# Zero fill of the unused partition halves of the key buffers kA and kB: split between GpSimd and VectorE, with one semaphore per buffer parity

A Trainium2 kernel in raw Bass, reviewed for correctness before it was run.

## The reference

~~~python
import numpy as np
import jax
import jax.numpy as jnp
def _softmax(x, axis=-1):
    return jax.nn.softmax(x, axis=axis)
def _gelu(x):
    return jax.nn.gelu(x, approximate=True)
def _silu(x):
    return jax.nn.silu(x)
def _sigmoid(x):
    return jax.nn.sigmoid(x)
def _layernorm(x, axis=-1, eps=1e-05):
    m = jnp.mean(x, axis=axis, keepdims=True)
    v = jnp.var(x, axis=axis, keepdims=True)
    return (x - m) / jnp.sqrt(v + eps)
def _scatter_add(tgt, idx, src, axis=0):
    return tgt.at[idx].add(src)
def _segment_sum(src, seg, n):
    return jax.ops.segment_sum(src, seg, n)
kernel_name = 'mk_lm_tower_d1_tok_ids768_r4_87e100'
def setup_inputs(seed: int=0):
    np.random.seed(seed)
    _w = jnp.asarray
    def _rec_inputs():
        import jax
        import jax.numpy as jnp
        _rk = jax.random.key(seed)
        x = jax.random.randint(jax.random.fold_in(_rk, 1), (8, 1024), 0, 31999, jnp.int32)
        mask_BS_i2_0 = jnp.where(jnp.ones((8, 1024), dtype=bool), 2, 0).astype(jnp.int32)
        return (x, mask_BS_i2_0)
    x, mask_BS_i2_0 = _rec_inputs()
    def _L0_tok_setup():
        import jax, jax.numpy as jnp
        import numpy as np
        VOCAB = 8000
        DIM = 192
        BATCH = 8
        SEQ = 512
        def _sinusoidal_pos(seq_len, dim):
            pos = jnp.arange(seq_len, dtype=jnp.float32)[:, None]
            ids = jnp.arange(dim, dtype=jnp.float32)[None, :]
            even_exp = jnp.floor(ids / 2.0) * 2.0 / dim
            angle = pos / jnp.power(10000.0, even_exp)
            return jnp.where(jnp.arange(dim) % 2 == 0, jnp.sin(angle), jnp.cos(angle))
        key = jax.random.key(seed)
        k1, k2, k3, k4 = jax.random.split(key, 4)
        input_tensor = jax.random.randint(k1, (BATCH, SEQ), 0, VOCAB)
        segment_label = jax.random.randint(k2, (BATCH, SEQ), 0, 3)
        token_table = jax.random.normal(k3, (VOCAB, DIM), dtype=jnp.float32) * 0.02
        segm_table = jax.random.normal(k4, (3, DIM), dtype=jnp.float32) * 0.02
        token_table = token_table.at[0].set(0.0)
        segm_table = segm_table.at[0].set(0.0)
        return {'input_tensor': input_tensor, 'segment_label': segment_label, 'token_table': token_table, 'segm_table': segm_table}
    _L0_tok_all = _L0_tok_setup()
    _L0_tok_in = {k: v for k, v in _L0_tok_all.items() if k in ('token_table', 'segm_table')}
    del _L0_tok_all
    def _L0_attn_setup():
        import jax, jax.numpy as jnp
        import numpy as np
        B, N, C = (8, 256, 192)
        H = 12
        D = C // H
        SCALE = D ** (-0.5)
        EPS = 1e-05
        def _layer_norm(x):
            mean = x.mean(-1, keepdims=True)
            var = ((x - mean) ** 2).mean(-1, keepdims=True)
            return (x - mean) / jnp.sqrt(var + EPS)
        key = jax.random.key(seed)
        k1, k2, k3 = jax.random.split(key, 3)
        x = jax.random.normal(k1, (B, N, C), dtype=jnp.float32)
        qkv_weight = jax.random.normal(k2, (3 * C, C), dtype=jnp.float32) * C ** (-0.5)
        proj_weight = jax.random.normal(k3, (C, C), dtype=jnp.float32) * C ** (-0.5)
        return {'x': x, 'qkv_weight': qkv_weight, 'proj_weight': proj_weight}
    _L0_attn_all = _L0_attn_setup()
    _L0_attn_in = {k: v for k, v in _L0_attn_all.items() if k in ('qkv_weight', 'proj_weight')}
    del _L0_attn_all
    def _L0_ffn_setup():
        import jax, jax.numpy as jnp
        import numpy as np
        QN, QP = (-8, 7)
        def round_pass(x):
            return x + jax.lax.stop_gradient(jnp.round(x) - x)
        def _quant_act(x, alpha_a):
            a = alpha_a.mean()
            return round_pass(jnp.clip(x / a, QN, QP))
        def _quant_w(w, alpha_w):
            return round_pass(jnp.clip(w / alpha_w[:, None], QN, QP))
        key = jax.random.key(seed)
        ks = jax.random.split(key, 9)
        B, S, D, H = (16, 256, 192, 768)
        def unif(k, shape):
            return jax.random.uniform(k, shape, jnp.float32, 0.02, 0.1)
        return {'x0': jax.random.normal(ks[0], (B, S, D), jnp.float32), 'w1': jax.random.normal(ks[1], (H, D), jnp.float32) * 0.02, 'b1': jax.random.normal(ks[2], (H,), jnp.float32) * 0.02, 'alpha_w1': unif(ks[3], (H,)), 'alpha_a1': unif(ks[4], (D,)), 'w2': jax.random.normal(ks[5], (D, H), jnp.float32) * 0.02, 'b2': jax.random.normal(ks[6], (D,), jnp.float32) * 0.02, 'alpha_w2': unif(ks[7], (D,)), 'alpha_a2': unif(ks[8], (H,))}
    _L0_ffn_all = _L0_ffn_setup()
    _L0_ffn_in = {k: v for k, v in _L0_ffn_all.items() if k in ('w1', 'b1', 'alpha_w1', 'alpha_a1', 'w2', 'b2', 'alpha_w2', 'alpha_a2')}
    del _L0_ffn_all
    return {'x': x, 'mask_BS_i2_0': mask_BS_i2_0, 'L0_tok_token_table': _L0_tok_in['token_table'], 'L0_tok_segm_table': _L0_tok_in['segm_table'], 'L0_attn_qkv_weight': _L0_attn_in['qkv_weight'], 'L0_attn_proj_weight': _L0_attn_in['proj_weight'], 'L0_ffn_w1': _L0_ffn_in['w1'], 'L0_ffn_b1': _L0_ffn_in['b1'], 'L0_ffn_alpha_w1': _L0_ffn_in['alpha_w1'], 'L0_ffn_alpha_a1': _L0_ffn_in['alpha_a1'], 'L0_ffn_w2': _L0_ffn_in['w2'], 'L0_ffn_b2': _L0_ffn_in['b2'], 'L0_ffn_alpha_w2': _L0_ffn_in['alpha_w2'], 'L0_ffn_alpha_a2': _L0_ffn_in['alpha_a2']}
def reference(x, mask_BS_i2_0, L0_tok_token_table, L0_tok_segm_table, L0_attn_qkv_weight, L0_attn_proj_weight, L0_ffn_w1, L0_ffn_b1, L0_ffn_alpha_w1, L0_ffn_alpha_a1, L0_ffn_w2, L0_ffn_b2, L0_ffn_alpha_w2, L0_ffn_alpha_a2):
    import jax
    import jax.numpy as jnp
    def _L0_tok_ref(input_tensor, segment_label, token_table, segm_table):
        import jax, jax.numpy as jnp
        import numpy as np
        VOCAB = 8000
        DIM = 192
        BATCH = 8
        SEQ = 512
        def _sinusoidal_pos(seq_len, dim):
            pos = jnp.arange(seq_len, dtype=jnp.float32)[:, None]
            ids = jnp.arange(dim, dtype=jnp.float32)[None, :]
            even_exp = jnp.floor(ids / 2.0) * 2.0 / dim
            angle = pos / jnp.power(10000.0, even_exp)
            return jnp.where(jnp.arange(dim) % 2 == 0, jnp.sin(angle), jnp.cos(angle))
        batch, seq = input_tensor.shape
        pos = _sinusoidal_pos(seq, token_table.shape[1])
        tokens_embed = token_table[input_tensor]
        segments_embed = segm_table[segment_label]
        return segments_embed + pos[None, :, :] + tokens_embed
    def _L0_attn_ref(x, qkv_weight, proj_weight):
        import jax, jax.numpy as jnp
        import numpy as np
        B, N, C = (8, 256, 192)
        H = 12
        D = C // H
        SCALE = D ** (-0.5)
        EPS = 1e-05
        def _layer_norm(x):
            mean = x.mean(-1, keepdims=True)
            var = ((x - mean) ** 2).mean(-1, keepdims=True)
            return (x - mean) / jnp.sqrt(var + EPS)
        Bx, Nx, Cx = x.shape
        qkv = x @ qkv_weight.T
        qkv = qkv.reshape(Bx, Nx, 3, H, D).transpose(2, 0, 3, 1, 4)
        q, k, v = (qkv[0], qkv[1], qkv[2])
        q = _layer_norm(q) * SCALE
        k = _layer_norm(k)
        attn = jnp.einsum('bhnd,bhmd->bhnm', q, k)
        attn = jax.nn.softmax(attn, axis=-1)
        out = jnp.einsum('bhnm,bhmd->bhnd', attn, v)
        out = out.transpose(0, 2, 1, 3).reshape(Bx, Nx, Cx)
        return out @ proj_weight.T
    def _L0_ffn_ref(x0, w1, b1, alpha_w1, alpha_a1, w2, b2, alpha_w2, alpha_a2):
        import jax, jax.numpy as jnp
        import numpy as np
        QN, QP = (-8, 7)
        def round_pass(x):
            return x + jax.lax.stop_gradient(jnp.round(x) - x)
        def _quant_act(x, alpha_a):
            a = alpha_a.mean()
            return round_pass(jnp.clip(x / a, QN, QP))
        def _quant_w(w, alpha_w):
            return round_pass(jnp.clip(w / alpha_w[:, None], QN, QP))
        xq = _quant_act(x0, alpha_a1)
        wq1 = _quant_w(w1, alpha_w1)
        x1 = jnp.einsum('bsd,hd->bsh', xq, wq1)
        x1 = x1 * alpha_w1 * alpha_a1.mean() + b1
        x1 = jax.nn.gelu(x1, approximate=False)
        x1 = jnp.clip(x1, -10.0, 10.0)
        hq = _quant_act(x1, alpha_a2)
        wq2 = _quant_w(w2, alpha_w2)
        x2 = jnp.einsum('bsh,dh->bsd', hq, wq2)
        x2 = x2 * alpha_w2 * alpha_a2.mean() + b2
        return x2
    h = _L0_tok_ref(x, mask_BS_i2_0, L0_tok_token_table, L0_tok_segm_table)
    h = h + _L0_attn_ref(_layernorm(h, axis=-1), L0_attn_qkv_weight, L0_attn_proj_weight)
    h = h + _L0_ffn_ref(_layernorm(h, axis=-1), L0_ffn_w1, L0_ffn_b1, L0_ffn_alpha_w1, L0_ffn_alpha_a1, L0_ffn_w2, L0_ffn_b2, L0_ffn_alpha_w2, L0_ffn_alpha_a2)
    return h
_drawn_inputs = setup_inputs
def setup_inputs(seed=0):
    import zlib
    import numpy as np
    out = dict(_drawn_inputs(seed))
    spreads = {}
    factors = {'L0_ffn_b1': 5.012,
     'L0_ffn_alpha_a2': 64.0,
     'L0_ffn_alpha_w1': 2.802,
     'L0_ffn_alpha_w2': 3.183}
    for name, (base, spread) in spreads.items():
        noise = np.random.default_rng([zlib.crc32(name.encode()), seed]).standard_normal(out[name].shape)
        drawn = base * np.exp(spread * noise) if base else spread * noise
        out[name] = jnp.asarray(drawn.astype(out[name].dtype))
    for name, factor in factors.items():
        out[name] = (out[name] * factor).astype(out[name].dtype)
    return out
~~~

## The kernel before

This version passed the check below.

Parts that the change does not touch are left out, as marked.

~~~python
from contextlib import ExitStack
import concourse.bass as bass
from concourse import mybir
F32 = mybir.dt.float32
F16 = mybir.dt.float16
BF16 = mybir.dt.bfloat16
I32 = mybir.dt.int32
ALU = mybir.AluOpType
ACT = mybir.ActivationFunctionType
X = mybir.AxisListType.X
P = 128
B, SEQ = 8, 1024
C = 192
H, D = 12, 16
HID = 768
TB = SEQ // P
TH = TB // 2
NQ = TH * P
HALVES = 2 * B
KC = C // 2
HB = HID // P
KP = 2 * C // P
WB = 3 * C // KC
GH = 4
HG = H // GH
VE = D + 1
VW = H * VE + 2 * D - VE
GROUPS = 2 * H
UNITS = HG * TB
EPS = 1e-5
QN, QP = -8.0, 7.0
GELU_CLIP = 10.0
ROUND = 1.5 * 2.0 ** 23
MAGIC = float(0x5F3759DF)
QK_SCALE = 64.0
H_SCALE = 1024.0
W_TOP = 8192.0
SCORE_SCALE = D ** -0.5 / QK_SCALE ** 2
PLAN = """
; Y0
Y1 ; Y2 w0
Y3 F0 ; F1
F2 ; F3 G0
G1 P0 ; G2
G3 H0 ; H1
H2 ; H3 l0
W0 W1 W2 ;
W3 W4 W5 ; R0 m0 N0
;
;
; I0 I1
I2 I3 A0 ; A1 A2
A3 ; B0 X0 X1 B1 X2 X3 r0 B2 X4 X5 r1 B3 C0 C1 C2 C3 r2 r3 S0 n0 n1
;
;
; x0
; D0
E0 n2 ; D1
x1 E1 n3 ;
; D2
E2 x2 ; D3
E3 x3 x4 x5 ;
"""
JOB_KINDS = "ABCDEFGHIWXY"
UNIT_WORK = [[[(w[0], int(w[1])) for w in half.split()] for half in line.split(";")]
             for line in PLAN.strip().split("\n")]
UNIT_WORK += [[[], []]] * (UNITS - len(UNIT_WORK))
JOBS = [w for unit in UNIT_WORK for part in unit for w in part if w[0] in JOB_KINDS]
X_UNIT = next(u for u, unit in enumerate(UNIT_WORK) if ("X", 0) in unit[0] + unit[1])
FIRST_PLAN = """
P0 R0 N0 A0 A1 A2 A3 v0 P0' R0' N0' B0 B1 r0 B2 r1 B3 r2 C0 C1 r3 C2 C3 S0
A0' A1' A2' A3' B0' B1' n0 n1 r0' r1' D0 E0 n2 B2' D1 E1 n3 B3' r2' C0' D2 E2 r3' D3 E3 S0'
n0' n1' C1' C2' C3' D0' E0' n2' D1' E1' n3' D2' E2' D3' E3'
"""
FIRST_WORK = [(w[0], int(w[1]), -1 if w[2:] else -2) for w in FIRST_PLAN.split()]
FIRST_GATHERED = range(3, 4)
GATHERED_BEFORE = {0: range(4, 8)}
GATHERED_AFTER = {0: range(8, 12), 1: range(12, HALVES)}
BANKS = 3
IN_TURN = [w for w in JOBS if w[0] not in "XB"]
LAG = {**dict.fromkeys("PNABCDE", 2), **dict.fromkeys("FGHIX", -1), "Y": -2, "W": 0}
PER_HALF = {**dict.fromkeys("ABCDEFGHIY", TH), **dict.fromkeys("XW", HB)}
def job_half(kind, s):
    return s + LAG[kind]
def job_runs(kind, s0):
    return s0 == 0 if kind == "W" else 0 <= job_half(kind, s0) < HALVES
def bank_of(job, s0):
    kind, t = job
    if s0 < 0:
        return jobs_of(s0).index((job, s0)) % BANKS
    return {"X": t % 2, "B": 2}[kind] if kind in "XB" else IN_TURN.index(job) % BANKS
def jobs_of(s0):
    if s0 < 0:
# ... lines 94 to 104 left out
def copied_by_act(kind, part, s0):
    return s0 < 0 and (kind in "ABCD" or (kind, part) == ("E", 1))
def layer(nc, x_tok, x_seg, tok_table, seg_table, w_qkv, w_proj, w1, b1, aw1, aa1, w2, b2, aw2, aa2,
          pos, out):
    ctx = ExitStack()
    with ctx:
        def sb(name, shape, dt=F32):
            return ctx.enter_context(nc.sbuf_tensor(name, shape, dt))
        def sem(name):
            return ctx.enter_context(nc.semaphore(name))
        h_all = sb("h_all", [P, B * TB * C])
        probs = sb("probs", [P, 2, GH, NQ])
        qT = sb("qT", [P, 2, H // 2, SEQ], F16)
        kA = sb("kA", [P, 2, H // 2, SEQ], F16)
        kB = sb("kB", [P, 2, H // 2, SEQ], F16)
        v_sb = sb("v_sb", [P, 2, TB, VW])
        o_nat = sb("o_nat", [P, TH, C])
# ... lines 122 to 138 left out
        def qk_at(half0, t):
            at = (half0 * TH + t) * 2 * C
            return start_f[:, at:at + 2 * C] if half0 < 2 else qk[t]
        def squares_at(half0, t):
            at = (2 * TH + t % 2) * 2 * C
            return start_f[:, at:at + 2 * C] if half0 < 2 else sq[:, t % 2]
        xq = sq[:, 1].bitcast(BF16).rearrange("p (t c) -> p t c", c=C)
        stack_f = stack[:].rearrange("p s n h a d -> p (s n h a d)")
# ... lines 147 to 151 left out
        vn, rn, wn = (sb(n, [P, 2, TH]) for n in ("vn", "rn", "wn"))
        vq, rq, wq_ = (sb(n, [P, TH, GROUPS]) for n in ("vq", "rq", "wq_"))
        ra2 = sb("ra2", [P, TH])
        rsum = sb("rsum", [P, H])
        gate_sb = sb("gate_sb", [P, 1])
        wh, wl = sb("wh", [P, KP, 3 * C], F16), sb("wl", [P, KP - 1, 3 * C], F16)
        wmean = sb("wmean", [P, KP, GROUPS])
        w_top, w_exp, w_scale, w_back = (sb(n, [P, 1]) for n in ("w_top", "w_exp", "w_scale", "w_back"))
        wpT = sb("wpT", [KC, 2, C])
        w1T = sb("w1T", [KC, 2, HID], BF16)
        w2T = sb("w2T", [P, HB, C], BF16)
        a1, ia1, a2, ia2 = (sb(n, [P, 1]) for n in ("a1", "ia1", "a2", "ia2"))
        bound, qlo, qhi = (sb(n, [P, 1]) for n in ("bound", "qlo", "qhi"))
        aw1_sb, iaw1, s1_sb, b1_sb = (sb(n, [P, HB]) for n in ("aw1_sb", "iaw1", "s1_sb", "b1_sb"))
        aw2c, iaw2 = sb("aw2c", [KC, 2]), sb("iaw2", [KC, 2])
        s2_row, b2_row = sb("s2_row", [P, C]), sb("b2_row", [P, C])
        ident = sb("ident", [P, P])
        ident_h = sb("ident_h", [P, P], F16)
        ident_b = sb("ident_b", [P, P], BF16)
        idx = sb("idx", [P, 2, B * TB], I32)
        wq_nat = start_f[0:KC, 0:2 * WB * C].rearrange("p (r c) -> p r c", c=2 * C)
        wp_nat = start_f[0:KC, 2 * WB * C:(2 * WB + 2) * C].rearrange("p (r c) -> p r c", c=C)
        aa1_in = start_f[:, (2 * WB + 2) * C:(2 * WB + 3) * C]
        aa2_in = start_f[:, (2 * WB + 3) * C:(2 * WB + 3) * C + HID]
        wT = qT[:].rearrange("p b i n -> p (b i n)").bitcast(F32)[:, 0:KP * 3 * C].rearrange("p (m c) -> p m c", m=KP)
        top_in = hq[0:KC].rearrange("p j n -> p (j n)").bitcast(F32)
        row_top, row_low, top_row = top_in[:, 0:WB], top_in[:, WB:2 * WB], top_in[:, 2 * WB:2 * WB + P]
        hq_f = hq[:].rearrange("p j n -> p (j n)").bitcast(F32)
        idx_in, idx_f = (hq_f[:, n * 2 * B * TB:(n + 1) * 2 * B * TB].rearrange("p (w b j) -> p w b j", w=2, b=B)
                         for n in (2, 3))
        idx_in = idx_in.bitcast(I32)
        qT_f = qT[:].rearrange("p b i n -> p (b i n)").bitcast(F32)[:, H // 4 * SEQ:H // 2 * SEQ]
        w1_nat = qT_f[:, 0:HB * C].rearrange("p (j c) -> p j c", c=C)
        w2_nat = qT_f[0:KC, HB * C:HB * C + 2 * HID].rearrange("p (r h) -> p r h", h=HID)
        ps_s = ctx.enter_context(nc.psum_tensor("ps_s", [P, GH, NQ], F32))
        ps_o = ctx.enter_context(nc.psum_tensor("ps_o", [P, NQ], F32))
        ps_j = ctx.enter_context(nc.psum_tensor("ps_j", [P, BANKS, 512], F32))
        idx_loaded, w_loaded, aw_loaded = sem("idx_loaded"), sem("w_loaded"), sem("aw_loaded")
        pos_loaded, ffn_loaded = sem("pos_loaded"), sem("ffn_loaded")
        seg_added, tok_added = ([sem(f"{n}{i}") for i in range(2)] for n in ("seg_added", "tok_added"))
        idx_ready, ident_ready, filled = sem("idx_ready"), sem("ident_ready"), sem("filled")
        pool_step, dve_step = sem("pool_step"), sem("dve_step")
        weights_ready = sem("weights_ready")
        top_ready, top_mm = sem("top_ready"), sem("top_mm")
        ones_written, ffn_quantised = sem("ones_written"), sem("ffn_quantised")
        hn_ready, stack_ready, xq_ready, hq_ready = (
            sem(n) for n in ("hn_ready", "stack_ready", "xq_ready", "hq_ready"))
        scores_mm, exp_done, heads_mm, heads_out = (
            sem(n) for n in ("scores_mm", "exp_done", "heads_mm", "heads_out"))
        squared, summed, high_ready = sem("squared"), sem("summed"), sem("high_ready")
        out_ready, stored = sem("out_ready"), sem("stored")
        job_mm = {k: sem(f"{k}_mm") for k in PER_HALF}
        job_out = {k: sem(f"{k}_out") for k in PER_HALF}
        E_odd_out = sem("E_odd_out")
        def out_sems(kind):
            return [job_out["E"], E_odd_out] if kind == "E" else [job_out[kind]]
        def nth(half, t, per):
            return half * per + (t + 1)
        def h_tile(half, t):
            return h_all[:, bass.ds(half * (TH * C) + t * C, C)]
        def bank(job, s0):
            return ps_j[:, bank_of(job, s0), :]
        def bank16(job, s0, dt):
            return bank(job, s0).bitcast(dt)
        def attends(s0):
            return 0 <= s0 < HALVES
        def copies(s0, s, kind, t):
            if kind not in "ABCDEGI":
                return []
            half0 = job_half(kind, s0)
            tile, par = half0 % 2 * TH + t, half0 // 2 % 2
            ps, ps16 = bank((kind, t), s0), bank16((kind, t), s0, BF16 if kind == "I" else F16)
            three = lambda a: a[:, 0:KP * P].rearrange("p (m n) -> p m n", m=KP)
            two = lambda a: a[0:KC, 0:2 * P].rearrange("p (k n) -> p k n", k=2)
            six = lambda a: a[:, 0:H // 2 * P].rearrange("p (i n) -> p i n", n=P)
            here = slice(tile * P, (tile + 1) * P)
            if kind == "A":
                return [(hT[:, t], three(ps16))]
            if kind == "G":
                return [(oT[0:KC, t], two(ps))]
            if kind == "B":
                return [(qk_at(half0, t), ps[:, 0:2 * C])]
            if kind == "C":
                return [(v_sb[:, par, tile, 0:H * VE].rearrange("p (h e) -> p h e", e=VE)[:, :, 0:D],
                         ps[:, 0:C].rearrange("p (h d) -> p h d", d=D))]
            if kind == "D":
                return [(qT[:, par, :, here], six(ps16))]
            if kind == "E":
                return [(kA[0:P // 2, par, :, here], six(ps16[0:P // 2])),
                        (kB[P // 2:P, par, :, here], six(ps16[P // 2:P]))]
            if kind == "I":
                return [(xqT[:, :, t * P:(t + 1) * P], two(ps16))]
# ... lines 244 to 258 left out
        def _(sp):
            sp.dma_start(idx_in[:, 0], x_tok.rearrange("b (p j) -> p b j", j=TB)).then_inc(idx_loaded, 16)
            sp.dma_start(idx_in[:, 1], x_seg.rearrange("b (p j) -> p b j", j=TB)).then_inc(idx_loaded, 16)
            pos_v = pos.rearrange("(p j) c -> p (j c)", j=TB)
            def load_pos(b):
                sp.dma_start(h_all[:, b * TB * C:(b + 1) * TB * C], pos_v).then_inc(pos_loaded, 16)
                sp.wait_ge(pos_loaded, 16 * (b + 1))
            load_pos(0)
            for n in range(2):
                sp.dma_start(wq_nat[:, :, n * C:(n + 1) * C],
                             w_qkv.rearrange("(r p) c -> p r c", p=KC)).then_inc(w_loaded, 16)
            sp.dma_start(wp_nat, w_proj.rearrange("(r p) c -> p r c", p=KC)).then_inc(w_loaded, 16)
            sp.dma_start(w1_nat, w1.rearrange("(p j) c -> p j c", j=HB)).then_inc(ffn_loaded, 16)
            sp.dma_start(w2_nat, w2.rearrange("(p r) h -> p r h", r=2)).then_inc(ffn_loaded, 16)
            for b in range(1, B):
                load_pos(b)
            def one(s0, s, b):
                if not job_runs("Y", s0):
                    return
                y = job_half("Y", s)
                sp.wait_ge(out_ready, nth(y, 0, 1))
                sp.dma_start(out_rows[:, bass.ds(b - 1, 1), s0 % 2 * TH * C:(s0 % 2 + 1) * TH * C],
                             h_all[:, bass.ds(y * (TH * C), TH * C)]).then_inc(stored, 16)
            out_rows = out.rearrange("b (p j) c -> p b (j c)", j=TB)
            halfsteps(sp, one)
            sp.wait_ge(stored, 16 * HALVES)
        @block.gpsimd
        def _(pool):
            def gather(table, which, half, done):
                for j in range(TH):
                    t = half * TH + j
                    nc.gpsimd.indirect_dma_start(
                        out=h_all[:, t * C:(t + 1) * C], out_offset=None, in_=table,
                        in_offset=bass.IndirectOffsetOnAxis(ap=idx[:, which, t:t + 1], axis=0),
                        compute_op=ALU.add).then_inc(done, 16)
            for m in (ident, ident_h, ident_b):
                nc.gpsimd.memset(m[:], 0.0).then_inc(pool_step, 1)
            for n, m in enumerate((ident, ident_h, ident_b)):
                pool.wait_ge(pool_step, n + 1)
                nc.gpsimd.affine_select(out=m[:], in_=m[:], compare_op=ALU.not_equal, fill=1.0, base=0,
                                        pattern=[[-1, P]], channel_multiplier=1).then_inc(ident_ready, 1)
            def fill(n, dst):
                if n == 0:
                    pool.wait_ge(ident_ready, 3)
                else:
                    pool.wait_ge(filled, n)
                nc.gpsimd.memset(dst.bitcast(F32), 0.0).then_inc(filled, 1)
            def zero_parts(b):
                fill(2 * b, kA[P // 2:P, b])
                fill(2 * b + 1, kB[0:P // 2, b])
            def add_segments(half):
                pool.wait_ge(pos_loaded, 16 * (half // 2 + 1))
                gather(seg_table, 1, half, seg_added[half % 2])
            def add_tokens(half):
                pool.wait_ge(seg_added[half % 2], 16 * TH * (half // 2 + 1))
                if half >= 2:
                    pool.wait_ge(tok_added[half % 2], 16 * TH * (half // 2))
                gather(tok_table, 0, half, tok_added[half % 2])
            pool.wait_ge(idx_ready, 1)
            for half in range(2):
                add_segments(half)
            pool.wait_ge(idx_ready, 2)
            for half in range(2):
                add_tokens(half)
            add_segments(2)
            for b in range(2):
                zero_parts(b)
            add_tokens(2)
            def gather_halves(halves):
                if halves:
                    add_segments(halves[0])
                for half in halves:
                    if half + 1 in halves:
                        add_segments(half + 1)
                    add_tokens(half)
            gather_halves(FIRST_GATHERED)
            def square(s0, s):
                if not job_runs("B", s0):
                    return
                half = job_half("B", s)
                for t in range(TH):
                    pool.wait_ge(job_out["B"], nth(half, t, TH))
                    if job_half("B", s0) or t >= 2:
                        pool.wait_ge(summed, half * TH + (t - 1))
                    nc.gpsimd.tensor_tensor(sq[:, t % 2], qk[t], qk[t], ALU.mult).then_inc(squared, 1)
            def split_low(s0, s):
                if not job_runs("D", s0):
                    return
                for t in range(TH):
                    pool.wait_ge(high_ready, nth(job_half("D", s), t, TH))
                    for high, low, src in stack_parts(t):
                        last = nc.gpsimd.tensor_tensor(low, src, high, ALU.subtract)
                    last.then_inc(stack_ready, 1)
            def add_result(s0, s):
                if not job_runs("Y", s0):
                    return
                y = job_half("Y", s)
                pool.wait_ge(job_out["Y"], nth(y, TH - 1, TH))
                nc.gpsimd.tensor_tensor(y_sb, y_sb, b2_row[:].unsqueeze(1).broadcast_to([P, TH, C]),
                                        ALU.add).then_inc(pool_step, 1)
                pool.wait_ge(pool_step, y + 4)
                hv = h_all[:, bass.ds(y * (TH * C), TH * C)]
                nc.gpsimd.tensor_tensor(hv, hv, gelu_f[:, TH * C:2 * TH * C],
                                        ALU.add).then_inc(out_ready, 1)
            def one(s0, s, b):
                gather_halves(GATHERED_BEFORE.get(s0, ()))
                add_result(s0, s)
# ... lines 366 to 368 left out
            for s in (-2, -1):
                split_low(s, s)
            halfsteps(pool, one)
        @block.scalar
        def _(act):
# ... lines 374 to 381 left out
            def copy_out(s0, s, kind, t):
                for part, (dst, src) in enumerate(copies(s0, s, kind, t)):
                    if not copied_by_act(kind, part, s0):
                        continue
                    half = job_half(kind, s)
                    if kind == "C" and t == 0:
                        act.wait_ge(ones_written, 1)
                    act.wait_ge(job_mm[kind], nth(half, t, TH))
                    scale = w_back[:] if kind in "BC" else 1.0
                    nc.scalar.activation(dst, src, ACT.Copy, scale=scale).then_inc(out_sems(kind)[part], 1)
            def square(s0, s, t):
                half = job_half("B", s)
# ... lines 394 to 397 left out
            def gelu_out(s0, s, j):
                half = job_half("X", s)
                act.wait_ge(job_mm["X"], nth(half, j, HB))
                if j == 0 and job_runs("Y", s0):
                    act.wait_ge(out_ready, nth(job_half("Y", s), 0, 1))
                nc.scalar.activation(gelu[:, j], bank(("X", j), s0), ACT.Gelu, bias=b1_sb[:, j:j + 1],
# ... lines 404 to 408 left out
            def one(s0, s, b):
                for u in range(UNITS):
                    if u == X_UNIT and job_runs("X", s0):
                        for j in range(HB):
                            gelu_out(s0, s, j)
# ... lines 414 to 422 left out
        def _(dve):
# ... lines 424 to 440 left out
            def norm_stats(which, half):
# ... lines 442 to 448 left out
                link(last)
                scale = 1.0 if which else H_SCALE ** -2
                link(ts(vn[:, which], mv[:, which, :, 1], EPS, scale, ALU.add, ALU.mult))
            def norm_roots(s0):
                lo = 0 if job_runs("P", s0) else 1
                hi = 2 if job_runs("H", s0) else 1
                if lo < hi:
                    rsqrt(rn[:, lo:hi], vn[:, lo:hi], wn[:, lo:hi])
            def first_norm(s0, s):
# ... lines 458 to 467 left out
                tt(h_parts[:, :, C:2 * C], hn, h_parts[:, :, 0:C], ALU.subtract).then_inc(hn_ready, 1)
            def quantise(dst, src, tmp, lo, hi):
                link(ts(tmp, src, lo, hi, ALU.max, ALU.min))
                return ts(dst, tmp, ROUND, -ROUND, ALU.add, ALU.add)
            def quantise_ffn():
                dve.wait_ge(ffn_loaded, 16 * 2)
# ... lines 474 to 487 left out
            def split_qk(s0, s, t):
# ... lines 489 to 492 left out
                link(tt(g(sq[:, t % 2]), g(qk_at(h0, t)), rq[:, t, 0:GROUPS].unsqueeze(2).broadcast_to([P, GROUPS, D]), ALU.mult))
                if t == 0 and job_runs("X", s0):
                    dve.wait_ge(job_mm["X"], nth(job_half("X", s), HB - 1, HB))
                if TH * h0 + t >= 2:
# ... lines 497 to 516 left out
            def job_result(s0, s, kind, t):
# ... lines 518 to 521 left out
                ps = bank(job, s0)
                for part, (dst, src) in enumerate(copies(s0, s, kind, t)):
                    if copied_by_act(kind, part, s0):
                        continue
                    dve.wait_ge(job_mm[kind], nth(half, t, TH))
                    if kind in "BC":
                        last = ts(dst, src, w_back[:], None, ALU.mult)
                    else:
                        last = nc.vector.tensor_copy(dst, src)
                    last.then_inc(out_sems(kind)[part], 1)
                if kind == "W":
                    dve.wait_ge(job_mm["W"], t + 1)
                    if t < 3:
                        nc.vector.tensor_copy(
                            w1T[:, :, 2 * t * P:2 * (t + 1) * P],
                            ps[0:KC, :].rearrange("p (k n) -> p k n", k=2)).then_inc(job_out["W"], 1)
                    else:
                        nc.vector.tensor_copy(
                            w2T[:, 2 * (t - 3):2 * (t - 2)].rearrange("p j (c r) -> p j c r", r=2),
# ... lines 541 to 554 left out
                if kind == "Y":
                    dve.wait_ge(job_mm["Y"], nth(half, t, TH))
                    if h0 >= 1 and t == 0:
                        dve.wait_ge(out_ready, nth(half - 1, 0, 1))
                    tt(y_sb[:, t], ps[:, 0:C], s2_row[:], ALU.mult).then_inc(job_out["Y"], 1)
            def start():
                nc.vector.memset(v_sb[:], 1.0).then_inc(ones_written, 1)
                dve.wait_ge(idx_loaded, 32)
                for w, rows in ((1, seg_table.shape[0]), (0, tok_table.shape[0])):
                    link(ts(idx_f[:, w], idx_in[:, w], 0.0, float(rows), ALU.is_lt, ALU.mult))
                    link(tt(idx_f[:, w], idx_f[:, w], idx_in[:, w], ALU.add))
                    ts(idx[:, w], idx_f[:, w].rearrange("p b j -> p (b j)"), 0.0, float(rows - 1),
                       ALU.max, ALU.min).then_inc(idx_ready, 1)
                dve.wait_ge(aw_loaded, 16 * 7)
                for a, ia, src, n in ((a1, ia1, aa1_in, C), (a2, ia2, aa2_in, HID)):
# ... lines 570 to 592 left out
                link(ts(w_scale[:], w_scale[:], W_TOP, None, ALU.mult))
                ts(w_back[:], w_top[:], 1.0 / (W_TOP * H_SCALE), None, ALU.mult)
                for m in range(KP):
                    nc.vector.tensor_copy(wT[:, m, 0:2 * C], ps_j[:, m, 0:2 * C])
                link(nc.vector.tensor_copy(wT[:, :, 2 * C:3 * C], ps_s[:, 0:KP, 0:C]))
                nc.vector.tensor_copy(wpT[:], ps_o[0:KC, 0:2 * C].rearrange("p (k c) -> p k c", k=2))
                g = wT[:, :, 0:2 * C].rearrange("p m (g d) -> p m g d", d=D)
                link(nc.vector.tensor_reduce(wmean[:], g, X, ALU.add))
                link(ts(wmean[:], wmean[:], -1.0 / D, None, ALU.mult))
                for m in range(KP):
                    g = wT[:, m, 0:2 * C].rearrange("p (g d) -> p g d", d=D)
                    last = tt(g, g, wmean[:, m].unsqueeze(2).broadcast_to([P, GROUPS, D]), ALU.add)
                link(last)
                link(ts(wT, wT, w_scale[:], None, ALU.mult))
            def split_weights():
                link(nc.vector.tensor_copy(wh[:], wT))
                tt(wl[:], wT[:, 0:KP - 1], wh[:, 0:KP - 1], ALU.subtract).then_inc(weights_ready, 1)
            def work(s0, s, kind, t):
                if kind == "P" and job_runs("P", s0):
                    p = job_half("P", s)
                    dve.wait_ge(tok_added[s0 % 2], (p - s0 % 2 + 2) * (TH * 8))
                    norm_stats(0, p)
                elif kind == "l" and job_runs("H", s0):
                    norm_stats(1, job_half("H", s))
                elif kind == "R":
                    norm_roots(s0)
                elif kind == "N" and job_runs("N", s0):
                    first_norm(s0, s)
                elif kind == "m" and job_runs("I", s0):
                    second_norm(s0, s)
                elif kind == "r" and job_runs("B", s0):
                    squares_sum(s0, s, t)
                elif kind == "S" and job_runs("B", s0):
                    qk_roots(s0, s)
                elif kind == "n" and job_runs("D", s0):
                    split_qk(s0, s, t)
                elif kind == "x" and job_runs("X", s0):
                    quantise_gelu(s0, s, t)
                elif kind == "v":
                    split_weights()
                elif kind == "w" and s0 == 0:
                    quantise_ffn()
                elif kind in job_out:
                    job_result(s0, s, kind, t)
            def one(s0, s):
                for u in range(UNITS):
                    for n, unit_part in enumerate(UNIT_WORK[u]):
                        if n == 1 and u % TB == 0:
                            if u == 0 and attends(s0 - 1):
                                head_outputs(s0 - 1, s - 1, HG - 1)
                            elif u and attends(s0):
                                head_outputs(s0, s, u // TB - 1)
                        for kind, t in unit_part:
                            work(s0, s, kind, t)
            start()
            for kind, t, s in FIRST_WORK:
                work(s, s, kind, t)
            for s in range(2):
                one(s, s)
            before = steps["done"]
            with dve.Fori(0, (B - 2) // 2) as turn:
                steps["turns"] = turn * LINKS_PER_TURN
                for k in range(4):
                    one(2 + k, turn * 4 + (2 + k))
            assert steps["done"] - before == LINKS_PER_TURN, steps["done"] - before
            steps["turns"] = ((B - 2) // 2 - 1) * LINKS_PER_TURN
            for s in range(HALVES - 2, HALVES + 2):
                one(s, s)
        @block.tensor
        def _(pe):
            mm = nc.tensor.matmul
            def start():
                pe.wait_ge(ident_ready, 3)
                pe.wait_ge(w_loaded, 16 * 3)
                for m in range(KP):
                    for r in range(WB):
                        dst = ps_j[:, m, r * KC:(r + 1) * KC] if r < 4 else ps_s[:, m, (r - 4) * KC:(r - 3) * KC]
                        nc.tensor.transpose(dst, wq_nat[:, r, m * P:(m + 1) * P], ident[0:KC, 0:KC])
                for k in range(2):
                    for r in range(2):
                        nc.tensor.transpose(ps_o[0:KC, k * C + r * KC:k * C + (r + 1) * KC],
                                            wp_nat[:, r, k * KC:(k + 1) * KC], ident[0:KC, 0:KC])
                pe.wait_ge(top_ready, 1)
                nc.tensor.transpose(ps_s[:, 3, 0:KC], top_row, ident[0:KC, 0:KC]).then_inc(top_mm, 1)
            def scores(s0, s, u):
                par, nh = s0 // 2 % 2, s0 % 2
                group, m = divmod(u, TB)
                if u == 0 and nh == 0:
                    if s0 <= 2:
                        pe.wait_ge(filled, 2 * (s0 // 2 + 1))
                    pe.wait_ge(job_out["D"], (s + 2) * TH)
                    pe.wait_ge(job_out["E"], (s + 2) * TH)
                    pe.wait_ge(E_odd_out, (s + 2) * TH)
                for j in range(GH):
                    if j % 2 == 0 and (u or attends(s0 - 1)):
                        pe.wait_ge(exp_done, 2 * UNITS * s + (2 * u - 1 + j // 2))
                    head = GH * group + j
                    k = kA if head % 2 == 0 else kB
                    last = mm(ps_s[:, j], k[:, par, head // 2, m * P:(m + 1) * P],
                              qT[:, par, head // 2, nh * NQ:(nh + 1) * NQ], start=True, stop=True)
                    if j % 2:
                        last.then_inc(scores_mm, 1)
            def heads(s0, s, u):
                par = s0 // 2 % 2
                group, m = divmod(u, TB)
                if u == 0 and s0 % 2 == 0:
                    pe.wait_ge(job_out["C"], (s + 2) * TH)
                if m == 0 and (group or attends(s0 - 1)):
                    pe.wait_ge(heads_out, HG * s + group)
                pe.wait_ge(exp_done, 2 * UNITS * s + (2 * u + 2))
                for j in range(GH):
                    last = mm(ps_o[32 * j:32 * j + 2 * D, :], v_sb[:, par, m, (GH * group + j) * VE:(GH * group + j) * VE + 2 * D],
                              probs[:, u % 2, j], start=(m == 0), stop=(m == TB - 1))
                last.then_inc(heads_mm, 1)
            def job(s0, s, kind, t):
                if not job_runs(kind, s0):
                    return
                half, h0 = job_half(kind, s), job_half(kind, s0)
                prior = job_before((kind, t), s0)
                if prior:
                    (pk, pt), back = prior
                    for out_sem in out_sems(pk):
                        pe.wait_ge(out_sem, nth(job_half(pk, s - back), pt, PER_HALF[pk]))
                ps = bank((kind, t), s0)
                if kind == "A":
                    if t == 0:
                        pe.wait_ge(hn_ready, nth(half, 0, 1))
                    for m in range(KP):
                        last = nc.tensor.transpose(bank16((kind, t), s0, F16)[:, m * P:(m + 1) * P],
                                                   h_parts[:, t, m * P:(m + 1) * P], ident_h[:])
                if kind == "B":
                    if (s0, t) == (-2, 0):
                        pe.wait_ge(weights_ready, 1)
                    pe.wait_ge(job_out["A"], nth(half, t, TH))
                if kind in "BC":
                    lo, hi = (0, 2 * C) if kind == "B" else (2 * C, 3 * C)
                    passes = [(m, wh[:, m, lo:hi]) for m in range(KP)] + [(m, wl[:, m, lo:hi]) for m in range(KP - 1)]
                    for n, (m, w) in enumerate(passes):
                        last = mm(ps[:, 0:hi - lo], hT[:, t, m], w, start=(n == 0), stop=(n == len(passes) - 1))
                if kind in "DE":
                    pe.wait_ge(stack_ready, nth(half, t, TH))
                    for i in range(H // 2):
                        src = stack[:, t % 2, "DE".index(kind), 2 * i:2 * i + 2].rearrange("p h a d -> p (h a d)")
                        last = nc.tensor.transpose(bank16((kind, t), s0, F16)[:, i * P:(i + 1) * P], src, ident_h[:])
                if kind == "F":
                    if t == 0:
                        pe.wait_ge(heads_out, nth(half, HG - 1, HG))
                    for g in range(HG):
                        last = nc.tensor.transpose(ps[:, g * P:(g + 1) * P], o_sb[:, g, t * P:(t + 1) * P], ident[:])
                if kind == "G":
                    pe.wait_ge(job_out["F"], nth(half, t, TH))
                    for k in range(2):
                        last = nc.tensor.transpose(ps[0:KC, k * P:(k + 1) * P], o_nat[:, t, k * KC:(k + 1) * KC], ident[:])
                if kind == "H":
                    pe.wait_ge(job_out["G"], nth(half, t, TH))
                    for k in range(2):
                        last = mm(ps[:, 0:C], oT[0:KC, t, k], wpT[:, k], start=(k == 0), stop=(k == 1))
                if kind == "I":
                    if t == 0:
                        pe.wait_ge(xq_ready, nth(half, 0, 1))
                    for k in range(2):
                        last = nc.tensor.transpose(bank16((kind, t), s0, BF16)[0:KC, k * P:(k + 1) * P],
                                                   xq[:, t, k * KC:(k + 1) * KC], ident_b[:])
                if kind == "X":
                    if t == 0:
                        pe.wait_ge(job_out["I"], nth(half, TH - 1, TH))
                    for k in range(2):
                        last = mm(ps, w1T[:, k, t * P:(t + 1) * P], xqT[:, k], start=(k == 0), stop=(k == 1))
                if kind == "W":
                    pe.wait_ge(ffn_quantised, 1 + t // 3)
                    for n in range(4):
                        if t < 3:
                            k, j = n // 2, 2 * t + n % 2
                            last = nc.tensor.transpose(ps[0:KC, n * P:(n + 1) * P], w1_nat[:, j, k * KC:(k + 1) * KC], ident[:])
                        else:
                            j, r = 2 * (t - 3) + n // 2, n % 2
                            last = nc.tensor.transpose(ps[:, n * KC:(n + 1) * KC], w2_nat[:, r, j::HB], ident[0:KC, 0:KC])
                if kind == "Y":
                    if t == 0:
                        pe.wait_ge(hq_ready, nth(half, HB - 1, HB))
                    for j in range(HB):
                        last = mm(ps[:, 0:C], hq[:, j, t * P:(t + 1) * P], w2T[:, j], start=(j == 0), stop=(j == HB - 1))
                last.then_inc(job_mm[kind], 1)
            def one(s0, s, b):
                for u in range(UNITS):
# ... lines 778 to 780 left out
                    for kind, t in first:
                        if kind in job_mm:
                            job(s0, s, kind, t)
                    if u and attends(s0):
                        heads(s0, s, u - 1)
                    elif not u and attends(s0 - 1):
                        heads(s0 - 1, s - 1, UNITS - 1)
                    for kind, t in second:
# ... lines 789 to 791 left out
            for kind, t, s in FIRST_WORK:
                if kind in JOB_KINDS:
                    job(s, s, kind, t)
            halfsteps(pe, one)
LINKS_PER_TURN = 4 * 54
_INS = ['x', 'mask_BS_i2_0', 'L0_tok_token_table', 'L0_tok_segm_table', 'L0_attn_qkv_weight',
# ... lines 798 to 806 left out
def kernel(**inputs):
# ... lines 808 to 812 left out
    for name, a in [(n, inputs[n]) for n in _INS] + [("positions", positions())]:
        a = np.ascontiguousarray(a)
        arrays[f"in_{name}"] = a
        args.append(nc.dram_tensor(f"in_{name}", a.shape, mybir.dt.from_np(a.dtype), kind="ExternalInput").ap())
    out = nc.dram_tensor("out", (B, SEQ, C), F32, kind="ExternalOutput").ap()
# ... lines 818 to 821 left out
~~~

## The change

Each key buffer keeps one 64-partition half at zero, so that a 128-row score matmul picks out either the even or the odd head. Only parity 0 is needed before attention starts, so GpSimd now zeroes only that parity in its prologue and reaches the next token gather sooner. VectorE zeroes parity 1 during half-step 0, through a new plan item `z0`. A semaphore per parity, `zero_halves[par]`, tells TensorE when both halves of that parity are ready.

~~~diff
--- before.py
+++ after.py
@@ -37,9 +37,9 @@
 W_TOP = 8192.0
 SCORE_SCALE = D ** -0.5 / QK_SCALE ** 2
 PLAN = """
 ; Y0
-Y1 ; Y2 w0
+Y1 ; Y2 w0 z0
 Y3 F0 ; F1
 F2 ; F3 G0
 G1 P0 ; G2
 G3 H0 ; H1
@@ -188,9 +188,10 @@
         ps_j = ctx.enter_context(nc.psum_tensor("ps_j", [P, BANKS, 512], F32))
         idx_loaded, w_loaded, aw_loaded = sem("idx_loaded"), sem("w_loaded"), sem("aw_loaded")
         pos_loaded, ffn_loaded = sem("pos_loaded"), sem("ffn_loaded")
         seg_added, tok_added = ([sem(f"{n}{i}") for i in range(2)] for n in ("seg_added", "tok_added"))
-        idx_ready, ident_ready, filled = sem("idx_ready"), sem("ident_ready"), sem("filled")
+        idx_ready, ident_ready = sem("idx_ready"), sem("ident_ready")
+        zero_halves = [sem(f"zero_halves{b}") for b in range(2)]
         pool_step, dve_step = sem("pool_step"), sem("dve_step")
         weights_ready = sem("weights_ready")
         top_ready, top_mm = sem("top_ready"), sem("top_mm")
         ones_written, ffn_quantised = sem("ones_written"), sem("ffn_quantised")
@@ -296,17 +297,8 @@
             for n, m in enumerate((ident, ident_h, ident_b)):
                 pool.wait_ge(pool_step, n + 1)
                 nc.gpsimd.affine_select(out=m[:], in_=m[:], compare_op=ALU.not_equal, fill=1.0, base=0,
                                         pattern=[[-1, P]], channel_multiplier=1).then_inc(ident_ready, 1)
-            def fill(n, dst):
-                if n == 0:
-                    pool.wait_ge(ident_ready, 3)
-                else:
-                    pool.wait_ge(filled, n)
-                nc.gpsimd.memset(dst.bitcast(F32), 0.0).then_inc(filled, 1)
-            def zero_parts(b):
-                fill(2 * b, kA[P // 2:P, b])
-                fill(2 * b + 1, kB[0:P // 2, b])
             def add_segments(half):
                 pool.wait_ge(pos_loaded, 16 * (half // 2 + 1))
                 gather(seg_table, 1, half, seg_added[half % 2])
             def add_tokens(half):
@@ -320,10 +312,12 @@
             pool.wait_ge(idx_ready, 2)
             for half in range(2):
                 add_tokens(half)
             add_segments(2)
-            for b in range(2):
-                zero_parts(b)
+            pool.wait_ge(ident_ready, 3)
+            nc.gpsimd.memset(kA[P // 2:P, 0].bitcast(F32), 0.0).then_inc(zero_halves[0], 1)
+            pool.wait_ge(zero_halves[0], 1)
+            nc.gpsimd.memset(kB[0:P // 2, 0].bitcast(F32), 0.0).then_inc(zero_halves[0], 1)
             add_tokens(2)
             def gather_halves(halves):
                 if halves:
                     add_segments(halves[0])
@@ -629,8 +623,11 @@
                 elif kind == "x" and job_runs("X", s0):
                     quantise_gelu(s0, s, t)
                 elif kind == "v":
                     split_weights()
+                elif kind == "z" and s0 == 0:
+                    nc.vector.memset(kA[P // 2:P, 1].bitcast(F32), 0.0).then_inc(zero_halves[1], 1)
+                    nc.vector.memset(kB[0:P // 2, 1].bitcast(F32), 0.0).then_inc(zero_halves[1], 1)
                 elif kind == "w" and s0 == 0:
                     quantise_ffn()
                 elif kind in job_out:
                     job_result(s0, s, kind, t)
@@ -678,9 +675,9 @@
                 par, nh = s0 // 2 % 2, s0 % 2
                 group, m = divmod(u, TB)
                 if u == 0 and nh == 0:
                     if s0 <= 2:
-                        pe.wait_ge(filled, 2 * (s0 // 2 + 1))
+                        pe.wait_ge(zero_halves[par], 2)
                     pe.wait_ge(job_out["D"], (s + 2) * TH)
                     pe.wait_ge(job_out["E"], (s + 2) * TH)
                     pe.wait_ge(E_odd_out, (s + 2) * TH)
                 for j in range(GH):
~~~

## The check

The check is the build for the chip, then a run in the instruction-level simulator with its race detector on. The run must end, and the outputs must be finite and agree with the reference within bounds. The ways it can end:

A. it passes
B. a data race: two accesses to the same memory (SBUF, PSUM or DRAM) that nothing orders, a PSUM bank conflict among them
C. a semaphore race: a wait that different increments can meet, or an increment or clear that is not ordered with a wait and can change what the wait sees
D. deadlock or hang: instructions wait on each other for ever, whether the build finds the cycle, the simulator stops, or the run times out
E. NaN or inf turns up in an output or on the way
F. wrong values: finite, but they differ from the reference by more than the check allows
G. a read of memory that was never written or still holds another tile's data, or an access out of bounds
H. the build refuses the kernel: no space, an operand or instruction that the hardware rules do not allow, or a check of the builder such as low-precision accumulation
I. the chip stops the program with an error

## The review, before the run

**Coverage of the zeroes.** `kA` is `[128, 2, 6, 1024]` F16. `kA[P // 2:P, 1].bitcast(F32)` is 64 partitions by 6 by 512 words, the whole upper half of parity 1. `kB[0:P // 2, 1]` is the matching lower half. These are the same access patterns as the old `fill`, so the bitcast and start partitions (64 and 0) are already proven. VectorE already runs `memset` on `v_sb`. No zero region is lost: parity 0 stays on GpSimd and parity 1 moves.

**Does `z0` run exactly once?** `work` guards it with `kind == "z" and s0 == 0`. VectorE builds `one` for s0 = 0 and 1, then 2 to 5 inside `Fori`, then 14 to 17. Only s0 = 0 matches, and it is outside the loop. `FIRST_PLAN` has no `z`. For other s0 the test falls through to `elif kind in job_out`, which has no `z`.

**Other readers of the plan.** `JOBS` filters by `JOB_KINDS`, which lacks `z`, so `IN_TURN` and the PSUM bank rotation do not shift. TensorE tests `kind in job_mm`. The existing lower-case `w0` has the same standing in the plan. `LINKS_PER_TURN` counts linked steps in the loop body only, and `z0` is neither linked nor in the loop.

**Readers against the writer, parity 1.** `scores` uses `par = s0 // 2 % 2`. At s0 = 0 and 1 it reads parity 0. Parity 1 is first read at s0 = 2, behind `pe.wait_ge(zero_halves[par], 2)` with par = 1. Two VectorE increments exist in total, so 2 means both memsets are done in whichever order they finish. On later loop turns the value is still 2 and the wait passes. s0 = 3, 14 and 15 follow in TensorE program order.

**Readers, parity 0.** At s0 = 0 the wait is `zero_halves[0] >= 2`. GpSimd supplies two increments, with its own wait for 1 between them. The Trainium skill's GPSIMD Engine Reference says consecutive Pool instructions do not synchronise the cores. The two memsets cover different partitions, and the wait and the final count of 2 settle the point for them. The s0 = 4 reads of parity 0 come later on TensorE.

**Other writers of the same tensors.** Job E with half0 = s0 + 2 writes parity 0 at s0 = -2 and -1, and parity 1 at s0 = 0 and 1. Its destinations are `kA[0:P // 2, par]` and `kB[P // 2:P, par]`, disjoint by partition from the zeroes. At s0 >= 0 `copied_by_act` is false, so E and `z0` share VectorE.

**Aliases.** The visible startup scratch lives in `start_f`, `qT` and `hq`. The definition of `start_f` is not shown. Any early user of the zeroed parity-1 halves would have collided with the old GpSimd fill, which waited on little besides `ident_ready`, `idx_ready` and gather semaphores. Any later one would have destroyed the zeroes. The previous version passed, so neither exists.

**Lost ordering.** The old wait for `filled >= 4` also ordered TensorE after earlier GpSimd work. The identity matrices are covered by `pe.wait_ge(ident_ready, 3)`, and the gathers have their own semaphores. GpSimd keeps its `ident_ready` wait. No visible use of `filled` remains.

**Deadlock.** `z0` waits for nothing itself. In its slot, `Y2` does not run at s0 = 0 (half -2) and `w0` waits for `ffn_loaded`, a DMA issued early by SP. TensorE needs parity 1 two half-steps later. The memsets delay VectorE by roughly 3 µs each, which changes no order.

**Semaphores, space, numerics.** There is one semaphore more and no new buffer. The value is still 0.0.

**Least trusted place.** The two back-to-back VectorE memsets incrementing `zero_halves[1]` with no wait between them, where GpSimd has one. Their bytes are disjoint, the sole consumer waits for the full total, and both increments come from one engine, so no partial count can release it.

Chances: A 94%, B 2%, C 1%, D 0.5%, E 0.5%, F 0.5%, G 0.5%, H 1%, I 0%.

Forecast: A

## The result

The version passed the check.

## Why

The change moves one producer to another engine, so the ordering of every zeroed half had to be rebuilt.

**Parity 1, the moved half.** VectorE writes `kA[P // 2:P, 1]` and `kB[0:P // 2, 1]`, and each memset adds one to `zero_halves[1]`. The branch `elif kind == "z" and s0 == 0` is built once. VectorE builds `one` for 0 and 1 before the loop, 2 to 5 inside it and 14 to 17 after it. The total is therefore 2.

TensorE first reads parity 1 at s0 = 2, where `s0 // 2 % 2` is 1, behind `pe.wait_ge(zero_halves[par], 2)`. Waiting for the full total means both memsets are done, in whichever order they finish. The loop body at s0 = 2 runs three times, and on the later trips the value is still 2. A wait for 1 would have covered one memset; the other would then have rested on VectorE's program order, since the E copies that TensorE also waits for come after `z0` on that engine.

**Parity 0, the half that stayed.** GpSimd gives two increments, with `pool.wait_ge(zero_halves[0], 1)` between them. TensorE waits for 2 at s0 = 0. Its parity-0 reads at s0 = 4 follow in its own program order.

**Two semaphores instead of one.** With two engines on one counter, the wait for 2 at half-step 0 would not itself say which memsets are done. It would rest on a longer order: VectorE reaches `z0` after its E copies in `FIRST_WORK`, TensorE's E transposes wait for `stack_ready`, and GpSimd raises that in `split_low`, which follows its memsets in program order. `zero_halves = [sem(f"zero_halves{b}") for b in range(2)]` gives each counter a single writing engine.

**Neighbouring writes.** Job E writes `kA[0:P // 2, par, :, here]` and `kB[P // 2:P, par, :, here]`. These partitions are disjoint from the zeroes, so E and `z0` need no order. Swapping the two partition ranges in the memsets would have made them overlap with E, and the memsets would have left the true unused halves unwritten.

**The plan string.** `z` is not in `JOB_KINDS`, so `JOBS`, `IN_TURN` and the bank rotation are unchanged. TensorE passes over it through `if kind in job_mm`. A capital letter added to `JOB_KINDS` would have shifted banks. The memsets are not linked, so `LINKS_PER_TURN` stays true.

**Progress.** `z0` has no wait of its own. In its unit, `Y2` is inactive at s0 = 0, and `w0` ahead of it waits on `ffn_loaded`, fed by DMAs that SP issues in its prologue. Nothing in that chain depends on TensorE reading parity 1.

**What decides.** The passing run shows that the whole version holds under the simulator and its race detector. The slips above are reasoned from the code; none of them was run. Some definitions are left out, `start_f` among them. That no scratch view overlaps the moved halves therefore rests on the passes before and after the change, not on a line that can be read. Whether GpSimd reaches its next gather sooner, and what the memsets cost VectorE, was not run.

## On a chip

The pass says nothing about time on a chip, such as how the two memsets delay VectorE's work in half-step 0. The hang that the Trainium skill's page "VectorE: DVE Perf Modes" describes needs an earlier instruction with two SBUF tensor inputs in different quadrants, and by the code a memset has no input, so the moved memsets cannot be that earlier instruction. No chip run is shown.

## The review in hindsight

The forecast was right. The deciding step was to count increments per semaphore: two from VectorE on `zero_halves[1]`, two from GpSimd on `zero_halves[0]`, and a wait for the full 2 on each. The check that `z0` is built once, outside `Fori`, and that `z` stays out of `JOB_KINDS` closed two other routes to a fault.

Two places were thinner than they looked. The aliasing paragraph argues from the earlier pass that no scratch user can collide. GpSimd's old waits do not carry over to VectorE by themselves, so an early scratch reader ordered only against GpSimd would have escaped that argument. The visible scratch views name `start_f`, `qT`, `hq`, `sq` and `stack`, not `kA` or `kB`, and the run found no such reader.

The review also did not say what one semaphore per parity gains. A single counter fed by both engines would have leaned on the longer order through `stack_ready`; with one per parity no such argument is needed.

## What to carry to other kernels

When part of an initialisation moves to another engine, check that each counter still has one ordered source of increments, or that the increments of its several engines are ordered through other semaphores, or that its wait asks for the full total. Here each parity has its own semaphore, one writing engine, and a wait for every increment it will get. Then count how often the moved code is built, outside and inside the loop, and check that a new plan item does not enter lists that set bank order or step counts.
